# A change to a kernel

A Trainium2 kernel in raw Bass. Each change is traced through the code before it is run; then its result is given, and at the end why.

## The inputs

The reference program's inputs, by name, type and shape:

~~~text
x: float32 [1250, 1024]
src: int32 [40000]
dst: int32 [40000]
L0_gnn_rms_w: float32 [1024]
L0_gnn_W_down: float32 [1024, 256]
L0_gnn_Wl: float32 [256, 256]
L0_gnn_Wr: float32 [256, 256]
L0_gnn_att: float32 [4, 64]
L0_gnn_W_up: float32 [256, 1024]
L0_mix_Wq: float32 [1024, 1024]
L0_mix_bq: float32 [1024]
L0_mix_Wk: float32 [1024, 1024]
L0_mix_bk: float32 [1024]
L0_mix_Wv: float32 [1024, 1024]
L0_mix_bv: float32 [1024]
L0_mix_Wo: float32 [1024, 1024]
L0_mix_bo: float32 [1024]
L0_ffn_gate_w: float32 [512, 1024]
L0_ffn_up_w: float32 [512, 1024]
L0_ffn_down_w: float32 [1024, 512]
L0_ffn_s_in: float32 [1]
L0_ffn_s_in_down: float32 [1]
~~~

## The kernel

This version passes the check below. Parts that the changes do not touch are left out, as marked.

~~~python
import math
from contextlib import ExitStack
import concourse.bass as bass
from concourse import mybir
ALU = mybir.AluOpType
ACT = mybir.ActivationFunctionType
AX = mybir.AxisListType
F32 = mybir.dt.float32
BF16 = mybir.dt.bfloat16
I32 = mybir.dt.int32
U8 = mybir.dt.uint8
P = 128
N = 1250
E = 40000
D = 1024
HID = 256
H = 4
DH = HID // H
MR = DH + 1
HR = DH + 2
SLOPE = 0.2
ROW = H * HR
I = 512
C = 10
NC = 128
NP = NC * C
LAST_ROWS = N - NC * (C - 1)
EP = 125
KB = D // P
R = 6
CAPS = (54, 41, 38, 36, 34, 33, 32, 30, 28, 26)
SLOTS = max(CAPS)
DEG_MAX, KEY_STEP = 1023.0, 2048.0
PAD = 64
DG_HI, DG_LO = 40, 32
TC = E // EP
PIECES = 4
TP = TC // PIECES
FAR = 1.0e30
LN_EPS = 1e-5
RMS_EPS = 1e-6
FP4_MAX, FP8_MAX = 6.0, 448.0
QB = 16
SCALE = (D // 16) ** -0.5
EXPONENT = 0x7F800000
TIE_UP = 1.0 + 2.0 ** -22
HALF = 512
NH2 = NP // 5
PRODUCTS_AT, GROUP_STEP = 240.0, {"p0": 26.0}
ROUND_0_AT, ROUND_STEP = 288.0, 9.55
P0_AT = 10
LOW, HIGH = range(4), range(4, 8)
GRAM = [(m, 1) for m in range(8)] + [(m, 0) for m in range(8)]
FROM_HIGH = [(h, m) for h in range(2) for m in (*HIGH, *LOW)]
FROM_LOW = [(0, m) for m in LOW] + [(1, m) for m in LOW] + [(0, m) for m in HIGH] + [(1, m) for m in HIGH]
ORDER = {"p": FROM_HIGH, "kv": FROM_LOW, "t1": FROM_LOW,
         "t2": [(4 * h + m, n) for n in range(2) for h in range(2) for m in range(4)]}
TURNED_AFTER = {("lin", 0): 2, ("gram", 2): 3, ("gram", 6): 4, ("gram", 7): 5, ("gram", 8): 6, ("gram", 10): 7,
                ("gram", 15): 8, ("p", 1): 9, ("p", 2): 10, ("p", 4): 11}
def rows(c):
    return NC if c < C - 1 else LAST_ROWS
def rounds():
    out = []
    for c, cap in enumerate(CAPS):
        turns = -(-cap // R)
        cuts = [cap * i // turns for i in range(turns + 1)]
        out += [(c, cuts[r], cuts[r + 1] - cuts[r], r == 0, r == turns - 1) for r in range(turns)]
    return out
ROUNDS = rounds()
LAST = len(ROUNDS) - 1
LAST_OF = [g for g, (_, _, _, _, last) in enumerate(ROUNDS) if last]
GATHERED = [sum(ROUNDS[i][2] for i in range(g % 4, g + 1, 4)) for g in range(LAST + 1)]
def product_groups():
    g = []
    for n in range(5):
        g += [("hid", 2 * n, "act"), ("hid", 2 * n + 1, "act")]
    g += [("lr", c, "act") for c in range(C)] + [("lin", 0, "act")]
    for kind, eng in (("gram", "act"), ("p", "dve"), ("kv", "dve"), ("t1", "act"), ("t2", "act")):
        for i in range(16):
            if kind == "t2" and i == 8:
                g += [("bias", 0, "dve"), ("bias", 1, "dve")]
            if kind == "p" and i == P0_AT:
                g.append(("p0", 0, "dve"))
            g.append((kind, i, eng))
    return g
def gps_layer(nc, x, src, dst, rms_w, w_down, wl, wr, att, w_up, wq, bq, wk_t, bk, wv_t, bv,
              wo_t, bo, gate_w, up_w, down_w, s_in, s_in_down, out):
    groups = product_groups()
    index_of = {(k, i): n for n, (k, i, _) in enumerate(groups)}
    taken = []
    count = {"act": 0, "dve": 0}
    for _, _, e in groups:
        count[e] += 1
        taken.append(count[e])
    with ExitStack() as ctx:
        def sb(name, shape, dt=F32):
            return ctx.enter_context(nc.sbuf_tensor(name, shape, dt))
        def ps(name, shape, dt=F32):
            return ctx.enter_context(nc.psum_tensor(name, shape, dt))
        def sem(name):
            return ctx.enter_context(nc.semaphore(name))
        msg_table = nc.dram_tensor("msg_table", (NP, ROW), F32, kind="Internal").ap()
        src_table = nc.dram_tensor("src_table", (1, E + PAD), I32, kind="Internal").ap()
        csr_dram = nc.dram_tensor("csr_dram", (3, DG_HI * DG_LO), F32, kind="Internal").ap()
        perm_dram = nc.dram_tensor("perm_dram", (NP, 3), F32, kind="Internal").ap()
        xr_table = nc.dram_tensor("xr_table", (NP, H * MR), F32, kind="Internal").ap()
        gnn_dram = nc.dram_tensor("gnn_dram", (NP, HID), F32, kind="Internal").ap()
        gu_dram = nc.dram_tensor("gu_dram", (P, KB, D), BF16, kind="Internal").ap()
        dn_dram = nc.dram_tensor("dn_dram", (P, 4, D), BF16, kind="Internal").ap()
        big_b = sb("big_b", [P, C * D])
        xhat = big_b[0:NC, :].rearrange("p (c d) -> p c d", c=C)
        mat_b = big_b[:, 0:KB * D].rearrange("p (k d) -> p k d", k=KB)
        bv_bc = big_b[:, KB * D:KB * D + D]
        bk_bc = big_b[:, KB * D + D:KB * D + 2 * D]
        xhat_t = sb("xhat_t", [P, KB, NP])
        big_a = sb("big_a", [P, KB * D])
        mat_a = big_a[:, :].rearrange("p (k d) -> p k d", k=KB)
# ... lines 118 to 121 left out
        xr_sb = sb("xr_sb", [NC, C, H * MR])
# ... lines 123 to 137 left out
        att_sb = sb("att_sb", [P, H, DH])
        watt = sb("watt", [P, 4, H])
        ident = sb("ident", [P, P])
# ... lines 141 to 156 left out
        bq_col = sb("bq_col", [P, KB])
# ... lines 158 to 170 left out
        acc = ps("acc", [P, 4, HALF])
        tp = ps("tp", [P, 2, HALF])
        tpb = ps("tpb", [P, 2, 2 * HALF], BF16)
# ... lines 174 to 180 left out
        xr_out, xr_in = sem("xr_out"), sem("xr_in")
# ... lines 182 to 200 left out
        tot_done, off_done, csr_done = sem("tot_done"), sem("off_done"), sem("csr_done")
        flag_in, flag_all = sem("flag_in"), sem("flag_all")
        order_done, over_done = sem("order_done"), sem("over_done")
        sort_const, sort_count, sort_sum, sort_row, sort_part, sort_place, sort_src, sort_pick, sort_put, sorted_src = (
            sem(f"sort_{k}") for k in ("const", "count", "sum", "row", "part", "place", "src", "pick", "put", "done"))
        sort_dve, over_tick = sem("sort_dve"), sem("over_tick")
        over_edge, over_near, over_idx, over_xg, over_z, over_e, over_dve = (
            sem(f"over_{k}") for k in ("edge", "near", "idx", "xg", "z", "e", "dve"))
        start_done, idx_done = sem("start_done"), sem("idx_done")
        acc_full = sem("acc_full")
        acc_taken = {"act": sem("acc_taken_act"), "dve": sem("acc_taken_dve")}
        w_quantized = sem("w_quantized")
        wmax_done, gmax_done = sem("wmax_done"), sem("gmax_done")
# ... lines 214 to 217 left out
        wq_done, wq_tp, wq_taken = sem("wq_done"), sem("wq_tp"), sem("wq_taken")
# ... lines 219 to 225 left out
        x2_full, x2_done = sem("x2_full"), sem("x2_done")
# ... lines 227 to 231 left out
        base = xhat
# ... lines 233 to 238 left out
        hidden = tail_mem[0:NC, 4 * D:4 * D + I]
        q_bf = [tail_mem[0:NC, (9 + i) * I:(10 + i) * I].bitcast(BF16) for i in range(2)]
        q_t = [tail_mem[:, (11 + i) * I:(12 + i) * I].bitcast(BF16).rearrange("p (k n) -> p k n", k=KB) for i in range(2)]
        h_bf = [tail_mem[0:NC, 13 * I + i * 256:13 * I + (i + 1) * 256].bitcast(BF16) for i in range(2)]
        h_t = [tail_mem[:, 14 * I + i * 256:14 * I + (i + 1) * 256].bitcast(BF16).rearrange("p (k n) -> p k n", k=4)
               for i in range(2)]
        gnn_tr = xr_sb[:, :, :].rearrange("p c f -> p (c f)")[:, 0:2 * NP].rearrange("p (k n) -> p k n", k=2)
        NB = (D + I) // QB
        blocks_of = tail_mem[0:NC, 15 * I:15 * I + 8 * NB].rearrange("p (a b) -> p a b", a=8)
        tail_max, tail_g = blocks_of[:, 0], blocks_of[:, 1]
        tail_factors = [(blocks_of[:, 4 + 2 * i], blocks_of[:, 5 + 2 * i]) for i in range(2)]
        gnn_out = [xr_sb[:, c, 0:HID] for c in range(C)]
        gnn_nat = [acc_sb[:, c, 0:HID] for c in range(C)]
        wgu_sb = wslot[1][:, :].bitcast(BF16).rearrange("p (k d) -> p k d", k=KB)
        wdn_sb = wslot[0][:, 0:4 * I].bitcast(BF16).rearrange("p (k d) -> p k d", k=4)
        wup_sb = wslot[0][:, 4 * I:4 * I + 2 * D].rearrange("p (k d) -> p k d", k=2)
        behind = (R + 1) * ROW
        wt = xg_mem[:, behind:behind + D]
        wq_bf = [xg_mem[:, behind + D + i * I:behind + D + (i + 1) * I].bitcast(BF16) for i in range(2)]
# ... lines 258 to 292 left out
        before = m_mem[0:EP, 1600:1600 + EP]
# ... lines 294 to 321 left out
        def view(n, d=HALF):
            return wslot[n % 2][:, :].rearrange("p (k d) -> p k d", d=d)
        def base_bank(c):
            return 2 if c == 1 else 0
        def top_slot(g):
            return ROUNDS[g][2] if g <= LAST else R
        block = ctx.enter_context(nc.Block())
        @block.sync
        def _(sp):
# ... lines 331 to 351 left out
            for q in range(12):
# ... lines 353 to 367 left out
                if q == 4:
                    sp.wait_ge(acc_taken["act"], taken[index_of["lin", 0]])
                    sp.dma_start(xr_table.rearrange("(c p) f -> p c f", p=NC), xr_sb[:]).then_inc(xr_out, 16)
                    sp.dma_start(msg_table.rearrange("(c p) f -> p c f", p=NC), acc_sb[:]).then_inc(table_out, 16)
                    sp.wait_ge(w_quantized, 1)
                    sp.dma_start(view(2), uses[2][1]).then_inc(w_in[0], 16)
                if q == 8:
                    sp.wait_ge(w_quantized, 2)
                    sp.dma_start(view(3), uses[3][1]).then_inc(w_in[1], 16)
                sp.wait_ge(wq_taken, q + 1)
                if q == 9:
                    sp.wait_ge(acc_full, index_of["gram", 15] + 1)
                    sp.dma_start(bv_bc, bv.rearrange("(a d) -> a d", a=1).to_broadcast([P, D])).then_inc(vb_in, 16)
                    sp.dma_start(bk_bc, bk.rearrange("(a d) -> a d", a=1).to_broadcast([P, D])).then_inc(vb_in, 16)
                st = wt_stage[q % 2]
                if q < 8:
# ... lines 384 to 390 left out
            for n in range(5, 11):
                sp.wait_ge(acc_full, read_by[n - 2])
                sp.dma_start(view(n), uses[n][1]).then_inc(w_in[n % 2], 16)
                if n == 8:
                    sp.wait_ge(acc_taken["dve"], taken[index_of["kv", 15]])
                    sp.dma_start(bias_bc, bo.rearrange("(a d) -> a d", a=1).to_broadcast([P, D])).then_inc(bo_in, 16)
            sp.wait_ge(acc_full, read_by[10])
            sp.wait_ge(wt_out[0], 16 * 6)
            sp.wait_ge(wt_out[1], 16 * 6)
            sp.dma_start(wdn_sb, dn_dram).then_inc(tail_w_in, 16)
            sp.dma_start(wgu_sb, gu_dram).then_inc(tail_w_in, 16)
            sp.dma_start(wup_sb, w_up.rearrange("(k p) d -> p k d", p=P)).then_inc(tail_w_in, 16)
            sp.wait_ge(acc_full, len(groups))
            for c in range(C - 1):
                sp.dma_start(base[:, c, :], x[c * NC:(c + 1) * NC, :]).then_inc(x_in[c], 16)
            sp.wait_ge(gnn_out_sem, 16 * C)
            for i, cs in enumerate((slice(0, 2), slice(2, C))):
                sp.dma_start(acc_sb[:, cs, 0:HID], gnn_dram.rearrange("(c p) f -> p c f", p=NC)[:, cs, :]).then_inc(gnn_in[i], 16)
            sp.wait_ge(gt_taken, C)
            sp.dma_start(x_last, x[(C - 1) * NC:N, :]).then_inc(x_in[C - 1], 16)
            for c in range(C):
                sp.wait_ge(y_done, c + 1)
                n = rows(c)
                sp.dma_start(out[c * NC:c * NC + n, :], base[0:n, c, :]).then_inc(stored, 16)
            sp.wait_ge(stored, 16 * C)
        @block.gpsimd
        def _(pool):
            steps = [0]
            def step(ins):
                steps[0] += 1
                ins.then_inc(pool_step, 1)
                pool.wait_ge(pool_step, steps[0])
            def by_block(to, factor, n):
                nb = n // QB
                v = to.rearrange("p (b i) -> p b i", i=QB)
                return nc.gpsimd.tensor_tensor(v, v, factor.unsqueeze(2).to_broadcast([to.shape[0], nb, QB]), ALU.mult)
            def enter_piece(q):
                pool.wait_ge(w_scaled, q + 1)
                by_block(wslot[(q // 4) % 2][:, (q % 4) * D:(q % 4 + 1) * D], w_factors[q % 3][1], D).then_inc(w_spread, 1)
            def leave_piece(q):
                pool.wait_ge(w_rounded, q + 1)
                by_block(wq_bf[q % 2], w_factors[q % 3][0], D).then_inc(wq_done, 1)
            def largest_weight(n):
                pool.wait_ge(wmax_done, n + 1)
                nc.gpsimd.partition_all_reduce(gmax[:, n:n + 1], wmax[:], P, bass.bass_isa.ReduceOp.max).then_inc(gmax_done, 1)
            step(nc.gpsimd.memset(ident[:], 0.0))
            step(nc.gpsimd.affine_select(out=ident[:], in_=ident[:], compare_op=ALU.not_equal, fill=1.0,
# ... lines 438 to 533 left out
            def add_bias(c):
                if c < C:
                    n = rows(c)
                    if c == 0:
                        pool.wait_ge(acc_taken["dve"], count["dve"])
                    pool.wait_ge(x_in[c], 32)
                    if c == C - 1:
                        pool.wait_ge(base_done, C - 1)
                    nc.gpsimd.tensor_tensor(base[0:n, c, :], x_last if c == C - 1 else base[:, c, :], bias_bc[0:n, :],
                                            ALU.add).then_inc(base_done, 1)
            def complete(g):
                c, j0, n, first, _ = ROUNDS[g]
                if first:
                    if g >= 1:
                        pool.wait_ge(lin_done, g)
                    cap = CAPS[c]
                    step(nc.gpsimd.tensor_scalar(beside[:, 0:cap, :], unused[:, c, 0:cap].unsqueeze(2).to_broadcast([NC, cap, H]), FAR, None, ALU.mult))
                    step(nc.gpsimd.tensor_tensor(beside[:, 0:cap, :], beside[:, 0:cap, :],
                                                 xr_sb[:, c, DH:H * MR:MR].unsqueeze(1).to_broadcast([NC, cap, H]), ALU.add))
                pool.wait_ge(xg_in[g % 4], 16 * GATHERED[g])
                lin = xg[g % 4][:, 0:n, DH:ROW:HR]
                nc.gpsimd.tensor_tensor(lin, lin, beside[:, j0:j0 + n, :], ALU.add).then_inc(lin_done, 1)
            def send_attention(c):
                pool.wait_ge(gnn_norm, c + 1)
                pool.indirect_dma_start(gnn_dram, bass.IndirectOffsetOnAxis(node_pi[:, c:c + 1], 0),
                                        gnn_out[c], None).then_inc(gnn_out_sem, 16)
            def invert_deviation(c):
                pool.wait_ge(stats2_done, c + 1)
                step(nc.gpsimd.tensor_tensor(rstd[:, c:c + 1], small[:, c:c + 1], minus_half[:, 0:1], ALU.pow))
                nc.gpsimd.tensor_tensor(less_mean[:, c:c + 1], less_mean[:, c:c + 1], rstd[:, c:c + 1],
                                        ALU.mult).then_inc(rstd2_done, 1)
            def rescale(g):
                c, _, n, _, _ = ROUNDS[g]
                if g >= 1:
                    pool.wait_ge(sum_done, g)
                pool.wait_ge(e_done, g + 1)
                nc.gpsimd.tensor_tensor(xg[g % 4][:, n, :].rearrange("p (h d) -> p h d", d=HR),
                                        acc_sb[:, c, :].rearrange("p (h d) -> p h d", d=HR),
                                        pz[:, g % 2, n, :].unsqueeze(2).to_broadcast([NC, H, HR]), ALU.mult).then_inc(rescaled, 1)
# ... lines 573 to 611 left out
        def _(pe):
            done = [0]
            def group(kind, i, products):
                n = index_of[kind, i]
                assert n == done[0]
                done[0] += 1
                if n >= 4:
                    pe.wait_ge(acc_taken[groups[n - 4][2]], taken[n - 4])
                for o, a, b, first, last in products:
                    if first is None:
                        mm = nc.tensor.transpose(o(acc[:, n % 4, :]), a, b)
                    else:
                        mm = nc.tensor.matmul(o(acc[:, n % 4, :]), a, b, start=first, stop=last)
                mm.then_inc(acc_full, 1)
            def count_receivers(q):
                pe.wait_ge(digits_done, q + 1)
                hi, lo = one_hot[q % 2]
                for t in range(TP):
                    mm = nc.tensor.matmul(hist_ps, hi[:, t, :], lo[:, t, :],
                                          start=(q == 0 and t == 0), stop=(q == PIECES - 1 and t == TP - 1))
                mm.then_inc(hist_read, 1)
# ... lines 633 to 655 left out
            def turn_weights(first, last):
                for q in range(first, last):
                    pe.wait_ge(wq_done, q + 1)
                    if q >= 2:
                        pe.wait_ge(wq_taken, q - 1)
                    for k in range(KB):
                        mm = nc.tensor.transpose(tpb[:, q % 2, k * P:(k + 1) * P], wq_bf[q % 2][:, k * P:(k + 1) * P], identb[:])
                    mm.then_inc(wq_tp, 1)
# ... lines 664 to 677 left out
            def turn_due(kind, i):
                q = TURNED_AFTER.get((kind, i))
                if q is not None:
                    turn_weights(q, q + 1)
            def sum_places():
                pe.wait_ge(order_done, 1)
                unordered = pe.value_load(flags_i[0:1, 0:1], min_val=0, max_val=1)
                with pe.If(unordered > 0):
                    pe.wait_ge(sort_const, 3)
                    pe.wait_ge(sort_count, 2)
                    for i in range(2):
                        mm = nc.tensor.matmul(tp[0:EP, i, :], before, place_of[:, i * HALF:(i + 1) * HALF], start=True, stop=True)
                    mm.then_inc(sort_sum, 1)
                    pe.wait_ge(sort_part, 1)
                    nc.tensor.matmul(tp[0:EP, 0, 0:N - 2 * HALF], before, place_of[:, 2 * HALF:N], start=True, stop=True).then_inc(sort_sum, 1)
                    pe.wait_ge(sort_part, 2)
# ... lines 694 to 707 left out
            def halves_in(kind, i, first_use):
                if i in (0, 4):
                    n = first_use + i // 4
                    pe.wait_ge(w_in[n % 2], 16 * (n // 2 + 1))
            def mul(kind, i, first_use, source):
                if kind != "p":
                    halves_in(kind, i, first_use)
                h, m = ORDER[kind][i]
                w = view(first_use + h)
                group(kind, i, [(lambda a: a, source[:, k, m * P:(m + 1) * P], w[:, k, :], k == 0, k == KB - 1)
                                for k in range(KB)])
            for i in range(16):
                if i == 0:
                    pe.wait_ge(acc_taken["act"], taken[index_of["gram", 7]])
                if i == 4:
                    pe.wait_ge(acc_taken["act"], taken[index_of["gram", 15]])
                if i == P0_AT:
                    pe.wait_ge(colsum_done, 1)
# ... lines 726 to 732 left out
            for i in range(16):
                if i in (0, 8):
                    pe.wait_ge(acc_taken["dve"], taken[index_of["p", 7 if i == 0 else 15]])
                mul("kv", i, 5, mat_b)
            for i in range(16):
                if i in (0, 8):
                    pe.wait_ge(acc_taken["dve"], taken[index_of["kv", 11 if i == 0 else 15]])
                mul("t1", i, 7, mat_a)
            for i in range(16):
                if i in (0, 8):
                    pe.wait_ge(acc_taken["act"], taken[index_of["t1", 11 if i == 0 else 15]])
                if i == 8:
                    for h in range(2):
                        group("bias", h, [(lambda a: a, bq_col[:, k:k + 1].to_broadcast([P, P]), mat_b[:, k, h * HALF:(h + 1) * HALF],
                                           k == 0, k == KB - 1) for k in range(KB)])
                halves_in("t2", i, 9)
                to, nb = ORDER["t2"][i]
                h, mb = divmod(to, 4)
                group("t2", i, [(lambda a: a, view(9 + h)[:, k, mb * P:(mb + 1) * P], mat_b[:, k, nb * HALF:(nb + 1) * HALF],
                                 k == 0, k == KB - 1) for k in range(KB)])
            def base_half(c, h):
                to = acc[0:NC, base_bank(c) + h, :]
                for k in range(KB):
                    nc.tensor.matmul(to, xhat_t[:, k, c * NC:(c + 1) * NC], mat_a[:, k, h * HALF:(h + 1) * HALF],
                                     start=(k == 0), stop=False)
            def base_product(c):
                pe.wait_ge(x2_done, 1 if c == 2 else c)
                for h in range(2):
                    base_half(c, h)
            def up(c):
                pe.wait_ge(gt_taken, c + 1)
                for h in range(2):
                    for k in range(2):
                        mm = nc.tensor.matmul(acc[0:NC, base_bank(c) + h, :], gnn_tr[:, k, c * NC:(c + 1) * NC],
                                              wup_sb[:, k, h * HALF:(h + 1) * HALF], start=False, stop=(k == 1))
                mm.then_inc(x2_full, 1)
            assert len(groups) % 4 == 0
            for c, h, i in ((0, 0, 12), (1, 0, 14), (0, 1, 15), (1, 1, 15)):
                pe.wait_ge(acc_taken["act"], taken[index_of["t2", i]])
                base_half(c, h)
            def turn_attention(c):
                if c >= 2:
                    pe.wait_ge(gt_taken, c - 1)
                pe.wait_ge(gnn_in[0 if c < 2 else 1], 16)
                for k in range(2):
                    mm = nc.tensor.transpose(tp[:, c % 2, k * NC:(k + 1) * NC], gnn_nat[c][:, k * P:(k + 1) * P], ident[0:NC, 0:NC])
                mm.then_inc(gt_tp, 1)
            turn_attention(0)
            turn_attention(1)
            pe.wait_ge(tail_w_in, 48)
            up(0)
            def turn_q(c):
                pe.wait_ge(q_done, c + 1)
                if c >= 1:
                    pe.wait_ge(q_taken, c)
                for k in range(KB):
                    mm = nc.tensor.transpose(tpb[:, 0, k * P:k * P + NC], q_bf[c % 2][:, k * P:(k + 1) * P], identb[0:NC, 0:NC])
                mm.then_inc(q_tp, 1)
            def gate_up(c):
                pe.wait_ge(q_taken, c + 1)
                pe.wait_ge(x2_done, 2)
                if c >= 1:
                    pe.wait_ge(hid_done, c)
                for h in range(2):
                    for k in range(KB):
                        mm = nc.tensor.matmul(acc[0:NC, 2 + h, :], q_t[c % 2][:, k, 0:NC], wgu_sb[:, k, h * HALF:(h + 1) * HALF],
                                              start=(k == 0), stop=(k == KB - 1))
                mm.then_inc(gu_full, 1)
            def down(c):
                pe.wait_ge(h_done, c + 1)
                if c >= 1:
                    pe.wait_ge(h_taken, c)
                for k in range(4):
                    mm = nc.tensor.transpose(tpb[:, 1, k * P:k * P + NC], h_bf[c % 2][:, k * P:(k + 1) * P], identb[0:NC, 0:NC])
                mm.then_inc(h_tp, 1)
                pe.wait_ge(h_taken, c + 1)
                if c >= 1:
# ... lines 810 to 812 left out
                for h in range(2):
                    for k in range(4):
                        mm = nc.tensor.matmul(tp[0:NC, h, :], h_t[c % 2][:, k, 0:NC], wdn_sb[:, k, h * HALF:(h + 1) * HALF],
                                              start=(k == 0), stop=(k == 3))
                mm.then_inc(down_full, 1)
            for c in range(2, C):
                turn_attention(c)
            up(1)
            for k in range(-1, C + 1):
                if k != 0 and max(k, 0) + 2 < C:
                    base_product(max(k, 0) + 2)
                    up(max(k, 0) + 2)
                if 0 <= k < C:
                    gate_up(k)
                if 0 <= k - 1 < C:
                    down(k - 1)
                if 0 <= k + 1 < C:
                    turn_q(k + 1)
        round_of, freed, at = {}, {}, PRODUCTS_AT
        early = {index_of["p", i]: 273.0 + 3 * i for i in range(3)}
        for n in range(index_of["p", 0], len(groups)):
# ... lines 834 to 836 left out
            if (kind, i) in TURNED_AFTER:
                at += 1.0
            if n in early:
                freed[n] = max(at, early[n]) + 1.0
                continue
            round_of[n] = max(0, math.ceil((at - ROUND_0_AT) / ROUND_STEP))
            freed[n] = max(at, ROUND_0_AT + round_of[n] * ROUND_STEP) + 1.5
        def due(engine, g):
            return [n for n in round_of if groups[n][2] == engine
                    and (round_of[n] == g if g is not None else round_of[n] > LAST)]
        @block.scalar
        def _(act):
            def normalize(c):
                act.wait_ge(rstd2_done, c + 1)
                if c >= 2:
                    act.wait_ge(q_done, c - 1)
                nc.scalar.activation(ln2[c % 2], base[:, c, :], ACT.Identity, scale=rstd[:, c:c + 1],
                                     bias=less_mean[:, c:c + 1]).then_inc(ln2_done, 1)
            def take_attention(c):
                act.wait_ge(gt_tp, c + 1)
                nc.scalar.copy(gnn_tr[:, :, c * NC:(c + 1) * NC],
                               tp[:, c % 2, 0:2 * NC].rearrange("p (k n) -> p k n", k=2)).then_inc(gt_taken, 1)
            def piece(q):
                act.wait_ge(wq_tp, q + 1)
                if q >= 2:
                    act.wait_ge(wt_out[q % 2], 16 * (q // 2))
                if q < 8:
                    nc.scalar.copy(wt_stage[q % 2], tpb[:, q % 2, :]).then_inc(wq_taken, 1)
                else:
                    nc.scalar.copy(wt_stage[q % 2].rearrange("p (i j o) -> p j i o", i=4, j=2),
                                   tpb[:, q % 2, :].rearrange("p (j i o) -> p j i o", i=4, j=2)).then_inc(wq_taken, 1)
            def take(n):
                kind, i, _ = groups[n]
                act.wait_ge(acc_full, n + 1)
                a = acc[:, n % 4, :]
                t = acc_taken["act"]
                if kind == "hid":
                    nn, mm = divmod(i, 2)
                    nc.scalar.copy(hid_t[:, mm, nn * NH2:(nn + 1) * NH2], a[:, 0:NH2]).then_inc(t, 1)
                elif kind == "lr":
                    if i == 0:
                        act.wait_ge(rstd_done, 2)
                        act.wait_ge(pool_const, 9)
                    nc.scalar.activation(acc_sb[:, i, :].rearrange("p (h d) -> p h d", d=HR)[:, :, 0:DH],
                                         a[0:NC, 0:HID].rearrange("p (h d) -> p h d", d=DH), ACT.Copy, scale=rrms[:, i:i + 1])
                    nc.scalar.activation(xr_sb[:, i, :].rearrange("p (h d) -> p h d", d=MR)[:, :, 0:DH],
                                         a[0:NC, HID:2 * HID].rearrange("p (h d) -> p h d", d=DH), ACT.Copy,
                                         scale=rrms[:, i:i + 1]).then_inc(t, 1)
                elif kind == "lin":
                    for c in range(C):
                        b = 2 * H * c
                        nc.scalar.activation(acc_sb[:, c, DH:ROW:HR], a[0:NC, b:b + H], ACT.Copy, scale=rrms[:, c:c + 1])
                        ins = nc.scalar.activation(xr_sb[:, c, DH:H * MR:MR], a[0:NC, b + H:b + 2 * H], ACT.Copy,
                                                   scale=rrms[:, c:c + 1])
                    ins.then_inc(t, 1)
                elif kind == "gram":
                    m, h = GRAM[i]
                    nc.scalar.copy(mat_a[:, m, h * HALF:(h + 1) * HALF], a).then_inc(t, 1)
                elif kind == "t1":
                    h, m = ORDER["t1"][i]
                    nc.scalar.copy(mat_b[:, m, h * HALF:(h + 1) * HALF], a).then_inc(t, 1)
                elif kind == "t2":
                    to, nb = ORDER["t2"][i]
                    nc.scalar.activation(mat_a[:, to, nb * HALF:(nb + 1) * HALF], a, ACT.Copy, scale=SCALE).then_inc(t, 1)
            for c in range(C):
                for h in range(2):
                    act.wait_ge(xt_tp, 2 * c + h + 1)
                    nc.scalar.copy(xhat_t[:, 4 * h:4 * h + 4, c * NC:(c + 1) * NC],
                                   tp[:, h, 0:4 * NC].rearrange("p (k n) -> p k n", k=4)).then_inc(xt_taken, 1)
                if c % 2:
                    if c == 1:
# ... lines 908 to 932 left out
            with act.If(rounds_over > 0):
                with act.Fori(0, rounds_over) as r:
                    for c in range(C):
                        act.wait_ge(over_z, r * C + (c + 1))
                        nc.scalar.activation(pz[:, 0], z[:, 0], ACT.Exp, scale=-1.0).then_inc(over_e, 1)
                act.wait_ge(over_done, 1)
            for g, (c, _, slots, _, _) in enumerate(ROUNDS):
                for n in due("act", g):
                    take(n)
                act.wait_ge(z_done, g + 1)
                for h in range(H):
                    ins = nc.scalar.activation(pz[:, g % 2, 0:slots + 1, h], z[:, g % 3, 0:slots + 1, h], ACT.Exp, scale=-1.0,
                                               bias=z[:, (g + 1) % 3, top_slot(g + 1), h:h + 1])
                ins.then_inc(e_done, 1)
                act.wait_ge(e_done, g + 1)
                for j in range(slots):
                    for h in range(H):
# ... lines 950 to 957 left out
            for k in range(-1, C + 1):
# ... lines 959 to 961 left out
                if 0 <= c < C:
                    act.wait_ge(gu_full, c + 1)
                    if c >= 2:
                        act.wait_ge(hid_done, c - 1)
                    nc.scalar.activation(silu[c % 2], acc[0:NC, 2, :], ACT.Silu, scale=cscale[0:NC, 0:1]).then_inc(silu_done, 1)
                c = k - 1
                if 0 <= c < C:
                    act.wait_ge(h_tp, c + 1)
                    if c >= 2:
                        act.wait_ge(down_full, c - 1)
                    nc.scalar.copy(h_t[c % 2][:, :, 0:NC], tpb[:, 1, 0:4 * P].rearrange("p (k n) -> p k n", k=4)[:, :, 0:NC]).then_inc(h_taken, 1)
                c = k + 1
                if 0 <= c < C:
# ... lines 975 to 979 left out
        def _(dve):
            steps = [0]
            def step(ins):
                steps[0] += 1
                ins.then_inc(dve_step, 1)
                dve.wait_ge(dve_step, steps[0])
# ... lines 986 to 1003 left out
            def round_to_fp4(v, to, t):
                step(nc.vector.tensor_scalar(t.bitcast(I32), v.bitcast(I32), EXPONENT, None, ALU.bitwise_and))
                step(nc.vector.tensor_scalar(t, t, 1.0, 4.0, ALU.max, ALU.min))
                step(nc.vector.scalar_tensor_tensor(v, t, 1.5 * 2.0 ** 22, v, ALU.mult, ALU.add))
                step(nc.vector.scalar_tensor_tensor(to, t, -1.5 * 2.0 ** 22, v, ALU.mult, ALU.add))
                return nc.vector.tensor_scalar(to, to, FP4_MAX, -FP4_MAX, ALU.min, ALU.max)
            def block_max(to, v):
                return nc.vector.tensor_reduce(to, v.rearrange("p (b i) -> p b i", i=QB), AX.X, ALU.max,
                                               apply_absolute_value=True)
# ... lines 1013 to 1043 left out
            def one_hots(q):
                if q >= 2:
                    dve.wait_ge(hist_read, q - 1)
                for i, w in enumerate((DG_HI, DG_LO)):
                    ins = nc.vector.tensor_tensor(one_hot[q % 2][i],
                                                  digit_f[:, i, q * TP:(q + 1) * TP].unsqueeze(2).to_broadcast([EP, TP, w]),
                                                  iota_b[0:EP, 0:w].unsqueeze(1).to_broadcast([EP, TP, w]), ALU.is_equal)
                ins.then_inc(digits_done, 1)
            for q in range(2):
                one_hots(q)
            def weight_max(n):
                dve.wait_ge(w_in[n % 2], 16 * (n // 2 + 1))
                if n >= 1:
                    dve.wait_ge(gmax_done, n)
                step(block_max(blk_max, wslot[n % 2][:, :]))
                nc.vector.tensor_reduce(wmax[:], blk_max, AX.X, ALU.max).then_inc(wmax_done, 1)
            def weight_scale(n):
                dve.wait_ge(gmax_done, n + 1)
                step(nc.vector.reciprocal(cscale[:, n:n + 1], gmax[:, n:n + 1]))
                step(nc.vector.tensor_scalar(gs[:, n:n + 1], cscale[:, n:n + 1], FP8_MAX * FP4_MAX, None, ALU.mult))
            def piece_scales(q):
                n, i = divmod(q, 4)
                if q >= 3:
                    dve.wait_ge(wq_done, q - 2)
                scales(blk_max[:, i * 64:(i + 1) * 64], gs[:, n:n + 1], w_factors[q % 3], (qs[:, 0], qs[:, 1])).then_inc(w_scaled, 1)
            def piece_rounded(q):
                dve.wait_ge(w_spread, q + 1)
                if q >= 2:
                    dve.wait_ge(wq_tp, q - 1)
                round_to_fp4(wslot[(q // 4) % 2][:, (q % 4) * D:(q % 4 + 1) * D], wq_bf[q % 2], wt).then_inc(w_rounded, 1)
            def weight_end(n):
                dve.wait_ge(w_rounded, 4 * n + 4)
                s = s_in_bc[:, 0:1] if n < 2 else s_in_bc[:, 1:2]
                step(nc.vector.tensor_scalar(cscale[:, n:n + 1], gs[:, n:n + 1], s, None, ALU.mult))
                nc.vector.reciprocal(cscale[:, n:n + 1], cscale[:, n:n + 1]).then_inc(w_quantized, 1)
# ... lines 1079 to 1167 left out
            def take(n):
                kind, i, _ = groups[n]
                dve.wait_ge(acc_full, n + 1)
                a = acc[:, n % 4, :]
                t = acc_taken["dve"]
                if kind in ORDER:
                    h, m = ORDER[kind][i]
                    cols = slice(h * HALF, (h + 1) * HALF)
                if kind == "p0":
                    nc.vector.scalar_tensor_tensor(p0_sb[:], bv_col[:], float(N), a[:, 0:KB], ALU.mult, ALU.add).then_inc(t, 1)
                elif kind == "p":
                    dve.wait_ge(vb_in, 32)
                    nc.vector.scalar_tensor_tensor(mat_b[:, m, cols], bv_bc[:, cols], colsum[:, m:m + 1], a,
                                                   ALU.mult, ALU.add).then_inc(t, 1)
                elif kind == "kv":
                    nc.vector.scalar_tensor_tensor(mat_a[:, m, cols], bk_bc[:, cols], p0_sb[:, m:m + 1], a,
                                                   ALU.mult, ALU.add).then_inc(t, 1)
                elif kind == "bias":
                    dve.wait_ge(bo_in, 16)
                    cols = slice(i * HALF, (i + 1) * HALF)
                    nc.vector.scalar_tensor_tensor(bias_bc[:, cols], a, SCALE, bias_bc[:, cols],
                                                   ALU.mult, ALU.add).then_inc(t, 1)
# ... lines 1190 to 1211 left out
                            take(index_of["p", i])
                weight_end(n)
            m4 = msum.rearrange("p (j h d) -> p j h d", j=R, d=DH)
            m_flat = msum.rearrange("p (j f) -> p j f", j=R)
            att_b = att_sb[0:NC].rearrange("p h d -> p (h d)").unsqueeze(1).to_broadcast([NC, R, HID])
            def add_receiver(g):
                c, _, n, _, _ = ROUNDS[g]
                dve.wait_ge(xg_in[g % 4], 16 * GATHERED[g])
                return nc.vector.tensor_tensor(m4[:, 0:n], xg[g % 4][:, 0:n, :].rearrange("p j (h d) -> p j h d", d=HR)[:, :, :, 0:DH],
                                               xr_sb[:, c, :].rearrange("p (h d) -> p h d", d=MR)[:, :, 0:DH].unsqueeze(1)
                                               .to_broadcast([NC, n, H, DH]), ALU.add)
            def close(g):
                c, _, n, _, last = ROUNDS[g]
                dve.wait_ge(mul_done, g + 1)
                dve.wait_ge(rescaled, g + 1)
                nc.vector.tensor_reduce(acc_sb[:, c, :], xg[g % 4][:, 0:n + 1, :].rearrange("p j f -> p f j"), AX.X, ALU.add).then_inc(sum_done, 1)
                if last:
                    dve.wait_ge(sum_done, g + 1)
                    heads = acc_sb[:, c, :].rearrange("p (h d) -> p h d", d=HR)
                    den = stats[:, 0, 0:H]
                    step(nc.vector.tensor_scalar(den, heads[:, :, MR], 1e-16, None, ALU.add))
                    step(nc.vector.reciprocal(den, den))
                    nc.vector.tensor_tensor(gnn_out[c].rearrange("p (h d) -> p h d", d=DH), heads[:, :, 0:DH],
                                            den.unsqueeze(2).to_broadcast([NC, H, DH]), ALU.mult).then_inc(gnn_norm, 1)
            for w in wt_out:
                dve.wait_ge(w, 16 * 6)
            rounds_over = dve.value_load(flags_i[0:1, 1:2], min_val=0, max_val=E)
            with dve.If(rounds_over > 0):
                seq = [0]
                def link(ins, r):
                    seq[0] += 1
                    ins.then_inc(over_dve, 1)
                    dve.wait_ge(over_dve, seq[0] if r is None else r * LINKS + (3 + seq[0]))
                LINKS = 18 * C
                dve.wait_ge(xr_in, 16 * C)
                nc.vector.tensor_tensor(next_edge, start_f, cap_f[:], ALU.add).then_inc(over_dve, 1)
                nc.vector.tensor_tensor(left, deg_f, cap_f[:], ALU.subtract).then_inc(over_dve, 1)
# ... lines 1249 to 1285 left out
            def residual(c):
                dve.wait_ge(x2_full, c + 1)
                dve.wait_ge(base_done, c + 1)
                nc.vector.tensor_tensor(base[:, c, :].rearrange("p (a b) -> p a b", a=2), acc[0:NC, base_bank(c):base_bank(c) + 2, :],
                                        base[:, c, :].rearrange("p (a b) -> p a b", a=2), ALU.add).then_inc(x2_done, 1)
                dve.wait_ge(x2_done, c + 1)
                nc.vector.bn_stats(stats[:, 0, :], base[:, c, 0:HALF])
                step(nc.vector.bn_stats(stats[:, 1, :], base[:, c, HALF:D]))
                step(nc.vector.bn_aggr(mean_var[:, c, :], stats[:].rearrange("p a b -> p (a b)")))
                nc.vector.tensor_scalar(less_mean[:, c:c + 1], mean_var[:, c, 0:1], -1.0, None, ALU.mult)
                nc.vector.tensor_scalar(small[:, c:c + 1], mean_var[:, c, 1:2], LN_EPS, None, ALU.add).then_inc(stats2_done, 1)
# ... lines 1297 to 1318 left out
            def rows_rounded(c):
                dve.wait_ge(q_spread, c + 1)
                if c >= 2:
                    dve.wait_ge(q_tp, c - 1)
                round_to_fp4(ln2[c % 2], q_bf[c % 2], qa).then_inc(q_rounded, 1)
            def hidden_rounded(c):
                dve.wait_ge(h_spread, c + 1)
                if c >= 2:
                    dve.wait_ge(h_tp, c - 1)
                round_to_fp4(hidden, h_bf[c % 2], qa[:, 0:I]).then_inc(h_rounded, 1)
            def finish(c):
                dve.wait_ge(down_full, c + 1)
                nc.vector.scalar_tensor_tensor(base[:, c, :].rearrange("p (a b) -> p a b", a=2), tp[0:NC, 0:2, :],
                                               cscale[0:NC, 2:3], base[:, c, :].rearrange("p (a b) -> p a b", a=2),
                                               ALU.mult, ALU.add).then_inc(y_done, 1)
            dve.wait_ge(xr_in, 16 * C)
            step(add_receiver(0))
            for g, (c, _, slots, first, _) in enumerate(ROUNDS):
                for n in due("dve", g):
                    take(n)
                zz, top = z[:, g % 3], z[:, (g + 1) % 3, top_slot(g + 1), :]
                if g >= 2:
                    dve.wait_ge(e_done, g - 1)
                step(nc.vector.scalar_tensor_tensor(m_flat[:, 0:slots], m_flat[:, 0:slots], 0.0, att_b[:, 0:slots], ALU.max, ALU.mult))
                step(nc.vector.tensor_reduce(zz[:, 0:slots, :], m4[:, 0:slots], AX.X, ALU.add))
                dve.wait_ge(lin_done, g + 1)
                step(nc.vector.tensor_tensor(zz[:, 0:slots, :], zz[:, 0:slots, :], xg[g % 4][:, 0:slots, DH:ROW:HR], ALU.add))
                if first:
                    if g >= 1:
                        dve.wait_ge(e_done, g)
                    step(nc.vector.tensor_copy(zz[:, slots, :], top_first[:, c, :]))
                nc.vector.tensor_reduce(top, zz[:, 0:slots + 1].rearrange("p j h -> p h j"), AX.X, ALU.min).then_inc(z_done, 1)
                dve.wait_ge(z_done, g + 1)
                if g < LAST:
# ... lines 1353 to 1373 left out
def kernel(x, src, dst, L0_gnn_rms_w, L0_gnn_W_down, L0_gnn_Wl, L0_gnn_Wr, L0_gnn_att, L0_gnn_W_up, L0_mix_Wq,
# ... lines 1375 to 1386 left out
    for name, a in given.items():
        a = np.ascontiguousarray(a)
        arrays[f"in_{name}"] = a
        args[name] = nc.dram_tensor(f"in_{name}", a.shape, mybir.dt.from_np(a.dtype), kind="ExternalInput").ap()
    args["out"] = nc.dram_tensor("out_x", (N, D), F32, kind="ExternalOutput").ap()
# ... lines 1392 to 1395 left out
~~~

## The check

Each version is built for the chip and then run in the instruction-level simulator with its race detector on. The run must end, and the outputs must be finite and agree with the reference within bounds. A version can fail by a data race, a semaphore race, a deadlock, NaN or inf, wrong values, a read of memory that it has not written, or a refusal by the build. The simulator fills memory that was never written with NaN and refuses most reads of bytes that still belong to an earlier tile.

## Change 1, to the kernel above

~~~diff
--- before.py
+++ after.py
@@ -47,14 +47,15 @@
 HALF = 512
 NH2 = NP // 5
 PRODUCTS_AT, GROUP_STEP = 240.0, {"p0": 26.0}
-ROUND_0_AT, ROUND_STEP = 288.0, 9.55
+ROUND_0_AT, ROUND_STEP = 286.0, 9.6
 P0_AT = 10
 LOW, HIGH = range(4), range(4, 8)
 GRAM = [(m, 1) for m in range(8)] + [(m, 0) for m in range(8)]
 FROM_HIGH = [(h, m) for h in range(2) for m in (*HIGH, *LOW)]
 FROM_LOW = [(0, m) for m in LOW] + [(1, m) for m in LOW] + [(0, m) for m in HIGH] + [(1, m) for m in HIGH]
 ORDER = {"p": FROM_HIGH, "kv": FROM_LOW, "t1": FROM_LOW,
-         "t2": [(4 * h + m, n) for n in range(2) for h in range(2) for m in range(4)]}
+         "t2": [(4 * h + m, n) for n in range(2) for h in range(2) for m in range(4)],
+         "base": [(c, h) for c in range(C) for h in range(2)]}
 TURNED_AFTER = {("lin", 0): 2, ("gram", 2): 3, ("gram", 6): 4, ("gram", 7): 5, ("gram", 8): 6, ("gram", 10): 7,
                 ("gram", 15): 8, ("p", 1): 9, ("p", 2): 10, ("p", 4): 11}
 def rows(c):
@@ -77,11 +78,10 @@
     g += [("lr", c, "act") for c in range(C)] + [("lin", 0, "act")]
     for kind, eng in (("gram", "act"), ("p", "dve"), ("kv", "dve"), ("t1", "act"), ("t2", "act")):
         for i in range(16):
-            if kind == "t2" and i == 8:
-                g += [("bias", 0, "dve"), ("bias", 1, "dve")]
             if kind == "p" and i == P0_AT:
                 g.append(("p0", 0, "dve"))
             g.append((kind, i, eng))
+    g += [("bias", 0, "dve"), ("bias", 1, "dve")] + [("base", i, "act") for i in range(2 * C)]
     return g
 def gps_layer(nc, x, src, dst, rms_w, w_down, wl, wr, att, w_up, wq, bq, wk_t, bk, wv_t, bv,
               wo_t, bo, gate_w, up_w, down_w, s_in, s_in_down, out):
@@ -204,6 +204,7 @@
         sort_const, sort_count, sort_sum, sort_row, sort_part, sort_place, sort_src, sort_pick, sort_put, sorted_src = (
             sem(f"sort_{k}") for k in ("const", "count", "sum", "row", "part", "place", "src", "pick", "put", "done"))
         sort_dve, over_tick = sem("sort_dve"), sem("over_tick")
+        xr_ps_done = sem("xr_ps_done")
         over_edge, over_near, over_idx, over_xg, over_z, over_e, over_dve = (
             sem(f"over_{k}") for k in ("edge", "near", "idx", "xg", "z", "e", "dve"))
         start_done, idx_done = sem("start_done"), sem("idx_done")
@@ -242,12 +243,15 @@
         h_bf = [tail_mem[0:NC, 13 * I + i * 256:13 * I + (i + 1) * 256].bitcast(BF16) for i in range(2)]
         h_t = [tail_mem[:, 14 * I + i * 256:14 * I + (i + 1) * 256].bitcast(BF16).rearrange("p (k n) -> p k n", k=4)
                for i in range(2)]
+        base_at = [xhat_t[:, :, c * NC:(c + 1) * NC] for c in range(C)]
         gnn_tr = xr_sb[:, :, :].rearrange("p c f -> p (c f)")[:, 0:2 * NP].rearrange("p (k n) -> p k n", k=2)
         NB = (D + I) // QB
         blocks_of = tail_mem[0:NC, 15 * I:15 * I + 8 * NB].rearrange("p (a b) -> p a b", a=8)
         tail_max, tail_g = blocks_of[:, 0], blocks_of[:, 1]
         tail_factors = [(blocks_of[:, 4 + 2 * i], blocks_of[:, 5 + 2 * i]) for i in range(2)]
         gnn_out = [xr_sb[:, c, 0:HID] for c in range(C)]
+        xr_ps = [tp[0:NC, c % 2, 0:HID] for c in range(C)]
+        att_ps = tpb[0:NC, 0, 0:2 * HID].bitcast(F32)
         gnn_nat = [acc_sb[:, c, 0:HID] for c in range(C)]
         wgu_sb = wslot[1][:, :].bitcast(BF16).rearrange("p (k d) -> p k d", k=KB)
         wdn_sb = wslot[0][:, 0:4 * I].bitcast(BF16).rearrange("p (k d) -> p k d", k=4)
@@ -400,7 +404,7 @@
             sp.dma_start(wdn_sb, dn_dram).then_inc(tail_w_in, 16)
             sp.dma_start(wgu_sb, gu_dram).then_inc(tail_w_in, 16)
             sp.dma_start(wup_sb, w_up.rearrange("(k p) d -> p k d", p=P)).then_inc(tail_w_in, 16)
-            sp.wait_ge(acc_full, len(groups))
+            sp.wait_ge(acc_full, index_of["bias", 1] + 1)
             for c in range(C - 1):
                 sp.dma_start(base[:, c, :], x[c * NC:(c + 1) * NC, :]).then_inc(x_in[c], 16)
             sp.wait_ge(gnn_out_sem, 16 * C)
@@ -741,35 +745,32 @@
             for i in range(16):
                 if i in (0, 8):
                     pe.wait_ge(acc_taken["act"], taken[index_of["t1", 11 if i == 0 else 15]])
-                if i == 8:
-                    for h in range(2):
-                        group("bias", h, [(lambda a: a, bq_col[:, k:k + 1].to_broadcast([P, P]), mat_b[:, k, h * HALF:(h + 1) * HALF],
-                                           k == 0, k == KB - 1) for k in range(KB)])
                 halves_in("t2", i, 9)
                 to, nb = ORDER["t2"][i]
                 h, mb = divmod(to, 4)
                 group("t2", i, [(lambda a: a, view(9 + h)[:, k, mb * P:(mb + 1) * P], mat_b[:, k, nb * HALF:(nb + 1) * HALF],
                                  k == 0, k == KB - 1) for k in range(KB)])
-            def base_half(c, h):
-                to = acc[0:NC, base_bank(c) + h, :]
-                for k in range(KB):
-                    nc.tensor.matmul(to, xhat_t[:, k, c * NC:(c + 1) * NC], mat_a[:, k, h * HALF:(h + 1) * HALF],
-                                     start=(k == 0), stop=False)
-            def base_product(c):
-                pe.wait_ge(x2_done, 1 if c == 2 else c)
-                for h in range(2):
-                    base_half(c, h)
+            for h in range(2):
+                group("bias", h, [(lambda a: a, bq_col[:, k:k + 1].to_broadcast([P, P]), mat_b[:, k, h * HALF:(h + 1) * HALF],
+                                   k == 0, k == KB - 1) for k in range(KB)])
+            pe.wait_ge(acc_taken["act"], taken[index_of["t2", 15]])
+            for i in range(2 * C):
+                c, h = ORDER["base"][i]
+                group("base", i, [(lambda a: a[0:NC, :], xhat_t[:, k, c * NC:(c + 1) * NC], mat_a[:, k, h * HALF:(h + 1) * HALF],
+                                   k == 0, k == KB - 1) for k in range(KB)])
             def up(c):
+                if c == 0:
+                    pe.wait_ge(acc_taken["act"], count["act"])
+                elif c >= 2:
+                    pe.wait_ge(x2_done, 1 if c == 2 else c)
                 pe.wait_ge(gt_taken, c + 1)
                 for h in range(2):
+                    to = acc[0:NC, base_bank(c) + h, :]
+                    nc.tensor.matmul(to, ident[:], base_at[c][:, 4 * h:4 * h + 4, :], start=True, stop=False)
                     for k in range(2):
-                        mm = nc.tensor.matmul(acc[0:NC, base_bank(c) + h, :], gnn_tr[:, k, c * NC:(c + 1) * NC],
+                        mm = nc.tensor.matmul(to, gnn_tr[:, k, c * NC:(c + 1) * NC],
                                               wup_sb[:, k, h * HALF:(h + 1) * HALF], start=False, stop=(k == 1))
                 mm.then_inc(x2_full, 1)
-            assert len(groups) % 4 == 0
-            for c, h, i in ((0, 0, 12), (1, 0, 14), (0, 1, 15), (1, 1, 15)):
-                pe.wait_ge(acc_taken["act"], taken[index_of["t2", i]])
-                base_half(c, h)
             def turn_attention(c):
                 if c >= 2:
                     pe.wait_ge(gt_taken, c - 1)
@@ -820,7 +821,6 @@
             up(1)
             for k in range(-1, C + 1):
                 if k != 0 and max(k, 0) + 2 < C:
-                    base_product(max(k, 0) + 2)
                     up(max(k, 0) + 2)
                 if 0 <= k < C:
                     gate_up(k)
@@ -840,6 +840,8 @@
                 freed[n] = max(at, early[n]) + 1.0
                 continue
             round_of[n] = max(0, math.ceil((at - ROUND_0_AT) / ROUND_STEP))
+            if kind == "base" and ORDER["base"][i][1] == 1:
+                round_of[index_of["base", ORDER["base"].index((ORDER["base"][i][0], 0))]] = round_of[n]
             freed[n] = max(at, ROUND_0_AT + round_of[n] * ROUND_STEP) + 1.5
         def due(engine, g):
             return [n for n in round_of if groups[n][2] == engine
@@ -895,6 +897,10 @@
                 elif kind == "t1":
                     h, m = ORDER["t1"][i]
                     nc.scalar.copy(mat_b[:, m, h * HALF:(h + 1) * HALF], a).then_inc(t, 1)
+                elif kind == "base":
+                    c, h = ORDER["base"][i]
+                    act.wait_ge(acc_full, index_of["base", ORDER["base"].index((c, 1))] + 1)
+                    nc.scalar.copy(base_at[c][:, 4 * h:4 * h + 4, :], a.rearrange("p (k n) -> p k n", k=4)).then_inc(t, 1)
                 elif kind == "t2":
                     to, nb = ORDER["t2"][i]
                     nc.scalar.activation(mat_a[:, to, nb * HALF:(nb + 1) * HALF], a, ACT.Copy, scale=SCALE).then_inc(t, 1)
@@ -936,10 +942,20 @@
                         act.wait_ge(over_z, r * C + (c + 1))
                         nc.scalar.activation(pz[:, 0], z[:, 0], ACT.Exp, scale=-1.0).then_inc(over_e, 1)
                 act.wait_ge(over_done, 1)
-            for g, (c, _, slots, _, _) in enumerate(ROUNDS):
+            def show_receivers(c):
+                nc.scalar.copy(xr_ps[c].rearrange("p (h d) -> p h d", d=DH),
+                               xr_sb[:, c, :].rearrange("p (h d) -> p h d", d=MR)[:, :, 0:DH]).then_inc(xr_ps_done, 1)
+            act.wait_ge(xr_in, 16 * C)
+            show_receivers(0)
+            show_receivers(1)
+            act.wait_ge(wq_taken, 12)
+            nc.scalar.copy(att_ps.rearrange("p (h d) -> p h d", d=DH), att_sb[0:NC]).then_inc(xr_ps_done, 1)
+            for g, (c, _, slots, first, _) in enumerate(ROUNDS):
                 for n in due("act", g):
                     take(n)
                 act.wait_ge(z_done, g + 1)
+                if first and 1 <= c < C - 1:
+                    show_receivers(c + 1)
                 for h in range(H):
                     ins = nc.scalar.activation(pz[:, g % 2, 0:slots + 1, h], z[:, g % 3, 0:slots + 1, h], ACT.Exp, scale=-1.0,
                                                bias=z[:, (g + 1) % 3, top_slot(g + 1), h:h + 1])
@@ -1215,10 +1231,12 @@
             m_flat = msum.rearrange("p (j f) -> p j f", j=R)
             att_b = att_sb[0:NC].rearrange("p h d -> p (h d)").unsqueeze(1).to_broadcast([NC, R, HID])
             def add_receiver(g):
-                c, _, n, _, _ = ROUNDS[g]
+                c, _, n, first, _ = ROUNDS[g]
+                if first:
+                    dve.wait_ge(xr_ps_done, max(3, c + 2))
                 dve.wait_ge(xg_in[g % 4], 16 * GATHERED[g])
                 return nc.vector.tensor_tensor(m4[:, 0:n], xg[g % 4][:, 0:n, :].rearrange("p j (h d) -> p j h d", d=HR)[:, :, :, 0:DH],
-                                               xr_sb[:, c, :].rearrange("p (h d) -> p h d", d=MR)[:, :, 0:DH].unsqueeze(1)
+                                               xr_ps[c].rearrange("p (h d) -> p h d", d=DH).unsqueeze(1)
                                                .to_broadcast([NC, n, H, DH]), ALU.add)
             def close(g):
                 c, _, n, _, last = ROUNDS[g]
@@ -1339,7 +1357,8 @@
                 zz, top = z[:, g % 3], z[:, (g + 1) % 3, top_slot(g + 1), :]
                 if g >= 2:
                     dve.wait_ge(e_done, g - 1)
-                step(nc.vector.scalar_tensor_tensor(m_flat[:, 0:slots], m_flat[:, 0:slots], 0.0, att_b[:, 0:slots], ALU.max, ALU.mult))
+                step(nc.vector.scalar_tensor_tensor(m_flat[:, 0:slots], m_flat[:, 0:slots], 0.0,
+                                                    att_ps.unsqueeze(1).to_broadcast([NC, slots, HID]), ALU.max, ALU.mult))
                 step(nc.vector.tensor_reduce(zz[:, 0:slots, :], m4[:, 0:slots], AX.X, ALU.add))
                 dve.wait_ge(lin_done, g + 1)
                 step(nc.vector.tensor_tensor(zz[:, 0:slots, :], zz[:, 0:slots, :], xg[g % 4][:, 0:slots, DH:ROW:HR], ALU.add))
~~~

### Trace

1. Hunks in order.
- Constants: `ROUND_0_AT, ROUND_STEP` become 286.0 and 9.6. `ORDER` gains "base", with 20 pairs (c, h).
- `product_groups`: the bias groups move behind t2, and 20 "base" groups on ACT follow.
- New semaphore `xr_ps_done`. New views: `base_at` (in `xhat_t`), `xr_ps` (`tp` banks 0 and 1), `att_ps` (`tpb` bank 0).
- SP: the wait before the x loads becomes `index_of["bias", 1] + 1`.
- PE: `base_half` and `base_product` go. Base groups come, and `up` opens each bank with an identity matmul.
- Schedule: `round_of` of (c,0) is set to that of (c,1).
- ACT: a "base" take, `show_receivers`, and a copy of `att_sb`.
- DVE: `add_receiver` and the attention multiply read PSUM.

2. Group numbers. The list has 10 hid + 10 lr + 1 lin + 16 gram + 17 p with p0 + 16 kv + 16 t1 + 16 t2 = 102, so t2 15 is n=101. Bias is 102 and 103, base is 104 to 123. The total of 124 is divisible by 4, as the removed assert required. Banks are n % 4: bias takes 2 and 3, base 0 takes 0, base 2 takes 2. PE waits by group n-4: base 0 on t2 14, base 1 on t2 15, base 2 on bias 0 (DVE), base 3 on bias 1. `taken` is computed from the new list, so the values match.

3. Does a base group read `mat_a` too early? `pe.wait_ge(acc_taken["act"], taken[index_of["t2", 15]])` stands before all of them, and ACT takes t2 in order. Bias reads `mat_b`, whose last writer is t1; t2 i=8 already waited for t1 15. Both reads are covered.

4. Does the base take overwrite `xhat_t` while PE still reads it? The take of (0,0) waits for `acc_full` >= 106, which is both halves of chunk 0. It then writes columns 0:128 of k 0:4, and (0,1) writes k 4:8. Middle trip c=5: groups 114 and 115, wait for 116. Last c=9: wait for 124. PE meanwhile reads only other column ranges. Hid, lr and gram precede on PE, whose matmuls complete in program order by the Trainium skill's tensor engine page. The old tail still read every chunk from 2 on through `base_product`, so late reuse of the buffer there is excluded.

5. Can the doubled wait deadlock? (c,1) at n needs n-4 = (c-2,1), never (c,0). For c=0, n=105 needs t2 15. The take of (c,0) therefore waits only on work that PE can issue. `round_of` of (c,0) rises to that of (c,1), and the reassigned dict key keeps its position, so `due` yields 104 before 105. Neither can slip behind a later group of ACT. For bias and base across engines: ACT at round g has issued all of round g-1, so DVE reaches its takes of round g. Dependencies run from lower to higher group numbers, with rounds nondecreasing as far as the printed formula shows. The lines that advance `at` are left out.

6. SP now loads x into `base` after `acc_full` >= 104. That covers t2 and bias, the last readers of `mat_b`. Base groups read `xhat_t` and `mat_a`, not `big_b`. `bv_bc` and `bk_bc` were read by DVE takes up to kv 15, which SP waited for at n == 8. No overlap remains.

7. `up`. up(0) waits for `count["act"]`, so every `base_at` chunk is written and banks 0 to 3 are drained of base; bias was drained before base 2 and 3. up(1) follows on PE in banks 2 and 3. up(2) waits for `x2_done` 1 and up(3) for 3, as the removed `base_product` did, so residual has read banks 0 and 1. Each half starts with `start=True` in its own bank, and the two gnn matmuls add to it. The stationary `ident[:]` is 128 by 128 fp32; the moving operand is 4 x 128 = 512 fp32 columns into one bank. Row p of product column (4h+k)*128+n comes back in the same place, so the value is right. The moving view is [128, 4, 128] against a [128, 512] output; equal counts, though the Trainium skill does not say whether a builder demands equal ranks.

8. `xr_ps_done` values: show 0 gives 1, show 1 gives 2, att 3, show 2 gives 4, show c gives c+2, show 9 gives 11. DVE waits max(3, c+2): 3, 3, 4, ..., 11. All increments come from ACT in order, so no wait can be met by another increment. Show c+1 is issued for c = 1..8, in the first round of chunk c.

9. Does ACT overwrite a bank that DVE reads? At c=1, show 2 writes `tp` bank 0. The last read of `xr_ps[0]` was an `add_receiver` in `step`, before the first round of chunk 1 computed its z, and ACT has waited for `z_done` g+1. The concurrent `add_receiver(g+1)` reads bank 1, since every chunk has at least five rounds. At c=8, show 9 writes bank 1 while chunk 8 uses bank 0. `att_ps` is in a third bank. The PSUM page's rule on two engines in one bank and quadrant is met.

10. Who else touches these banks? PE turns weights in `tpb`; `act.wait_ge(wq_taken, 12)` puts all 12 pieces and ACT's own reads before the `att_ps` copy. DVE waits for every `wt_out` before its rounds, so the pieces precede the ACT round loop and this wait ends. In the tail `turn_attention` writes `tp` only after `gnn_in`, which follows `gnn_out_sem` 16*C and thus every `gnn_norm`. `turn_q` is behind that too. Earlier sort and histogram uses of `tp` are partly left out; `xr_in` depends on the permutation that the histogram's results feed.

11. Sources. Show c+1 reads `xr_sb` chunk c+1 after `xr_in` 16*C. `close` writes `gnn_out[c]` there only for its own chunk, after DVE waited for that show. `att_sb` is read by ACT after wq_taken 12, which runs through DVE rounding, Pool and PE, so prepared constants are behind it; the line that fills `att_sb` is left out.

12. Operand legality: `add_receiver` has one SBUF and one PSUM input, and so does the multiply. ACT writes 4-byte elements to PSUM. `att_ps` is 512 bf16 columns = 1024 bytes = 256 fp32, equal to HID. The layout (h d) matches `m_flat`.

13. Weighing. The riskiest new access is the write of base products over `xhat_t`, closed by the wait for `acc_full` of (c,1). Next is the ACT rewrite of the `tp` banks, closed by `z_done` and `xr_ps_done`. What stays open is unseen early use of `tp` and the operand rank in `up`. The forecast is a pass.

Verdict before the run: it passes the check (chance of passing: 82 in 100).

### Result

The version passed the check.

## Why change 1 passed

A near version failed with a data race:

~~~text
PsumBankConflict: PSUM bank conflict (core 0): Activation READ(acc) and the earlier PE WRITE(acc) both use PSUM bank 1, partitions 0-31, and nothing orders them: the earlier instruction is PE instruction #1387 and engine Activation is only synchronized with PE instructions through #1377.
Prior Instruction I-3986 :  PE Matmult out=[dt.float32@acc_set+512:[[2048, 128], [1, 512]]] in=[dt.float32@big_a_set+1536:[[8192, 128], [1, 512]], dt.float32@xhat_t_set+1536:[[10240, 128], [1, 128]]] start_tensor_calc=False stop_tensor_calc=False tile_size=(128, 128) tile_position=(0, 0) 
[cut]
~~~

From that version to this one (the hunks that bear on the fault; 4 others are left out):

~~~diff
--- before.py
+++ after.py
@@ -56,5 +56,5 @@
 ORDER = {"p": FROM_HIGH, "kv": FROM_LOW, "t1": FROM_LOW,
          "t2": [(4 * h + m, n) for n in range(2) for h in range(2) for m in range(4)],
-         "base": [(0, 0), (1, 0), (0, 1), (1, 1)] + [(c, h) for c in range(2, C) for h in range(2)]}
+         "base": [(c, h) for c in range(C) for h in range(2)]}
 TURNED_AFTER = {("lin", 0): 2, ("gram", 2): 3, ("gram", 6): 4, ("gram", 7): 5, ("gram", 8): 6, ("gram", 10): 7,
                 ("gram", 15): 8, ("p", 1): 9, ("p", 2): 10, ("p", 4): 11}
~~~

`acc_taken["act"]` only counts. PE refills a bank in `group` after `pe.wait_ge(acc_taken[groups[n - 4][2]], taken[n - 4])`, and `taken` is counted in list order. ACT must therefore take its groups in list order. This rule comes from the code. The delicate line moves the take of (c,0) to the round of (c,1).

With `"base": [(c, h) for c in range(C) for h in range(2)]`, each pair is adjacent, for example 104 and 105. Raising the first to the second's round passes over no other group.

The near order was (0,0), (1,0), (0,1), (1,1), groups 104 to 107. If 106 and 107 fall in different rounds, ACT takes 104, 106, 105, 107. The increment of 106 then meets the count meant for 105.

The message fits. Offsets `big_a_set+1536` and `xhat_t_set+1536` are k=1 of base (2,1), group 109, in bank 1. Its guard is group 105, base (1,0). ACT's take of 105 waits for both halves of chunk 1, so through group 107. PE #1377 is then likely that group's last matmul. Eight of group 108 and two of 109 give #1387. The cut message does not identify the ACT read further; it is likely the take of 105.

On a chip. No chip run of this version is shown, and a pass in the simulator leaves that open.

The trace in hindsight. Step 5 decided it: "`due` yields 104 before 105. Neither can slip behind a later group of ACT". That keeps takes in list order, but the step asked about deadlock and never tied take order to the counts in `acc_taken`. Step 2 says "the values match" without that condition. Step 13 ranks the write over `xhat_t` as riskiest; the near run shows that take order was the delicate point.

The pass settles the open operand rank in `up` for this build, and the checker found no fault in early use of `tp` or the filling of `att_sb`. Steps 5, 10 and 11 named left-out lines. Step 9 also rests on the unprinted place of `add_receiver(g+1)` after `if g < LAST`.

To carry over. When a change moves the taking of one PSUM group to a later round, list the order of takes and check that it still equals the order in which a counting semaphore's thresholds were computed. A group lying between the moved one and its partner can supply the increment that releases the wrong bank.
